# A change to a kernel

A Trainium2 kernel in raw Bass. Each change is traced through the code before it is run; then its result is given, and at the end why.

## The inputs

The reference program's inputs, by name, type and shape:

~~~text
x: float32 [128, 32, 128]
ctx_1024: float32 [128, 257, 128]
mask_BxS2_bk0: bool [128, 257]
mask_Bx1x1xS2_if1: int32 [128, 1, 1, 257]
L0_xattn_g1: float32 [128]
L0_xattn_b1: float32 [128]
L0_xattn_g2: float32 [128]
L0_xattn_b2: float32 [128]
L0_xattn_Wq: float32 [128, 1024]
L0_xattn_Wkv: float32 [128, 2048]
L0_xattn_Wout: float32 [1024, 128]
L0_attn_W_in: float32 [128, 128]
L0_attn_b_in: float32 [128]
L0_attn_W_gate: float32 [128, 128]
L0_attn_b_gate: float32 [128]
L0_attn_forget_lambda: float32 [128]
L0_ffn_w_gate: float32 [384, 128]
L0_ffn_w_up: float32 [384, 128]
L0_ffn_w_down: float32 [128, 384]
L1_xattn_W_q: float32 [128, 128]
L1_xattn_b_q: float32 [128]
L1_xattn_W_k: float32 [128, 128]
L1_xattn_b_k: float32 [128]
L1_xattn_W_v: float32 [128, 128]
L1_xattn_b_v: float32 [128]
L1_xattn_W_o: float32 [128, 128]
L1_xattn_b_o: float32 [128]
L1_attn_W_qkv: float32 [128, 384]
L1_attn_b_qkv: float32 [384]
L1_attn_W_proj: float32 [128, 128]
L1_attn_b_proj: float32 [128]
L1_ffn_gate_w: float32 [16, 128]
L1_ffn_w_gate_up: float32 [16, 128, 128]
L1_ffn_w_down: float32 [16, 64, 128]
L1_ffn_shared_w_gate: float32 [352, 128]
L1_ffn_shared_w_up: float32 [352, 128]
L1_ffn_shared_w_down: float32 [128, 352]
L1_ffn_shared_gate_w: float32 [1, 128]
~~~

## The kernel

This version passes the check below. Parts that the changes do not touch are left out, as marked.

~~~python
from contextlib import ExitStack
import numpy as np
import concourse.bass as bass
from concourse import mybir
F32 = mybir.dt.float32
BF16 = mybir.dt.bfloat16
F32R = mybir.dt.float32r
U8 = mybir.dt.uint8
I32 = mybir.dt.int32
ALU = mybir.AluOpType
ACT = mybir.ActivationFunctionType
AX = mybir.AxisListType
ds = bass.ds
P = 128
B, L, D = 128, 32, 128
N_CTX = 257
TOK = B * L
TILES = TOK // P
BPT = P // L
CH = 512
CHUNKS = TOK // CH
# ... lines 22 to 24 left out
GROUPS = 4
# ... lines 26 to 32 left out
NEG0 = 3e38
# ... lines 34 to 49 left out
def ln_stats(k, stack, name, extra=None):
# ... lines 51 to 54 left out
    mean, rstd, twice = tile("mean"), tile("rstd"), tile("twice")
# ... lines 56 to 95 left out
        def _(act):
            for n, root in enumerate((rstd,) if extra is None else (rstd, twice)):
                act.wait_ge(inv_ready, n + 1)
                nc.scalar.activation(root[:], inv[:], ACT.Sqrt).then_inc(root_ready, 1)
    return (mean, rstd) if extra is None else (mean, rstd, twice)
def layer_norm_T(k, name, yT):
    nc = k.nc
    with ExitStack() as stack:
        mean, rstd = ln_stats(k, stack, name)
        z = stack.enter_context(nc.sbuf_tensor(f"{name}_z", [P, 2, 4, D], F32))
        bank = [stack.enter_context(nc.psum_tensor(f"{name}_ps{u}", [P, CH], F32)) for u in range(2)]
        z_ready, turned, copied = k.sem(f"{name}_z_ready"), k.sem(f"{name}_turned"), k.sem(f"{name}_copied")
        with nc.Block() as block:
            @block.vector
            def _(dve):
                with dve.Fori(0, CHUNKS // 4) as g:
                    for i in range(4):
                        c, u = g * 4 + i, i % 2
                        dve.wait_ge(turned, c + 1)
                        for j in range(4):
                            t = c * 4 + j
                            last = nc.vector.tensor_scalar(z[:, u, j, :], k.x[:, ds(t * D, D)], mean[:, ds(t, 1)],
                                                           rstd[:, ds(t, 1)], ALU.subtract, ALU.mult)
                        last.then_inc(z_ready, 1)
            @block.tensor
            def _(pe):
                pe.sem_inc(turned, 2)
                with pe.Fori(0, CHUNKS // 4) as g:
                    for i in range(4):
                        c, u = g * 4 + i, i % 2
                        pe.wait_ge(z_ready, c + 1)
                        pe.wait_ge(copied, c + 1)
                        for j in range(4):
                            last = nc.tensor.transpose(bank[u][:, j * P:(j + 1) * P], z[:, u, j, :], k.ident[:])
                        last.then_inc(turned, 1)
            @block.scalar
            def _(act):
                act.sem_inc(copied, 2)
                with act.Fori(0, CHUNKS // 4) as g:
                    for i in range(4):
                        c, u = g * 4 + i, i % 2
                        act.wait_ge(turned, c + 3)
                        nc.scalar.activation(yT[:, ds(c * CH, CH)], bank[u][:], ACT.Copy).then_inc(copied, 1)
                act.wait_ge(copied, CHUNKS + 2)
def key_order(cols, kt):
    return cols.rearrange("p (j t c) -> p t c j", j=KEY_STEP, t=2)[:, kt]
def setup(k, io):
    nc = k.nc
    keep = k.keep
    sb = lambda name, shape, dt=F32: keep.enter_context(nc.sbuf_tensor(name, shape, dt))
    k.x = sb("x", [P, TILES * D])
    k.stats = sb("stats", [P, TILES + 1, 6])
    k.ident = sb("ident", [P, P])
# ... lines 149 to 151 left out
    k.zero = sb("zero", [P, 1])
# ... lines 153 to 161 left out
    k.bo, k.bproj = sb("bo", [P, D]), sb("bproj", [P, D])
    k.w_in, k.w_gate = sb("w_inT", [P, P]), sb("w_gateT", [P, P])
    k.wq1, k.wk1, k.wv1, k.wo1 = (sb(n, [P, P]) for n in ("wq1T", "wk1T", "wv1T", "wo1T"))
# ... lines 165 to 170 left out
    (k.b_in, k.b_gate, k.lam, k.bq1, k.bk1, k.bv1, k.bq2, k.bk2, k.bv2, k.g2c, k.b2c, k.shg) = (
        k.cols[:, j:j + 1] for j in range(ROWS))
    k.xattn0_weights = ExitStack()
    k.A, k.U = (k.xattn0_weights.enter_context(nc.sbuf_tensor(n, [P, H, P], F32)) for n in ("A", "U"))
    with ExitStack() as stack:
# ... lines 176 to 192 left out
        turned, copied = k.sem("weights_turned"), k.sem("weights_copied")
# ... lines 194 to 260 left out
            def _(sp):
                sp.dma_start(k.x[:].rearrange("p (t d) -> p t d", d=D),
                             io["x"].rearrange("(t b) l d -> (b l) t d", b=BPT)).then_inc(x_loaded, 16)
                for dst, src in first[1::2]:
                    sp.dma_start(dst, src).then_inc(first_loaded, 16)
                for dst, src in by_sync:
                    sp.dma_start(dst, src).then_inc(loaded, 16)
                sp.wait_ge(mask_ready, 2)
                sp.dma_start(k.keep0, m0b[:]).then_inc(mask_stored, 16)
                sp.dma_start(k.keep1, m1b[:]).then_inc(mask_stored, 16)
                sp.wait_ge(mask_stored, 32)
# ... lines 272 to 323 left out
            def _(act):
                for dst, src in first[0::2]:
                    act.dma_start(dst, src).then_inc(first_loaded, 16)
                for n in range(len(groups)):
                    act.wait_ge(turned, n + 1)
                    nc.scalar.activation(*filled(n), ACT.Copy).then_inc(copied, 1)
                act.wait_ge(copied, len(groups))
# ... lines 331 to 352 left out
def wait(eng, sem, count):
    if not isinstance(count, int) or count > 0:
        eng.wait_ge(sem, count)
# ... lines 356 to 358 left out
def run_steps(eng, step, lead, lag=0, rest=8):
    for s in range(-lead, 8):
        step(s // 8, s % 8)
    with eng.Fori(1, (B - rest) // 8) as g:
        for j in range(8):
            step(g, j)
    for s in range(B - rest, B + lag):
        step(s // 8, s % 8)
def live(g, j, ahead, n=B):
    return not isinstance(g, int) or 0 <= 8 * g + j + ahead < n
def xattn0_inputs(k, io, stack):
    nc = k.nc
    k.latT = stack.enter_context(nc.sbuf_tensor("latT", [P, TOK], F32))
    k.tailT = stack.enter_context(nc.sbuf_tensor("tailT", [P, B], F32))
    with ExitStack() as st:
        z2 = st.enter_context(nc.sbuf_tensor("lat_z2", [P, 2, 4, D], F32))
        lat = st.enter_context(nc.sbuf_tensor("lat_affine", [P, 2, 4, D], F32))
        tail = st.enter_context(nc.sbuf_tensor("ctx_tail_affine", [P, 2, D], F32))
        bank = [st.enter_context(nc.psum_tensor(f"lat_ps{u}", [P, CH], F32)) for u in range(2)]
        tail_ps = st.enter_context(nc.psum_tensor("lat_ps_tail", [P, P], F32))
        z2_ready, z2_act, turned, copied = k.sem("lat_z2_ready"), k.sem("lat_z2_act"), k.sem("lat_turned"), k.sem("lat_copied")
        offset, offset_ready = st.enter_context(nc.sbuf_tensor("lat_offset", [P, TILES], F32)), k.sem("lat_offset_ready")
        scaled, affine_ready, stored = k.sem("lat_scaled"), k.sem("lat_affine_ready"), [k.sem(f"lat_stored{u}") for u in range(2)]
        tail_z, tail_scaled, tail_turned, tail_stored = (k.sem(f"ctx_tail_{n}") for n in ("z", "scaled", "turned", "stored"))
        spread = lambda a: a[:].unsqueeze(1).broadcast_to([P, 4, D])
        k.latents_stored = [(tail_stored, 16)] + [(sem, 16 * CHUNKS // 2 + 16) for sem in stored]
        mean, rstd, twice = ln_stats(k, st, "lat_ln", k.ctx_tail[:])
# ... lines 386 to 408 left out
            def _(pool):
                pool.wait_ge(tail_z, 1)
                nc.gpsimd.tensor_tensor(tail[:, 0, :], tail[:, 0, :], k.g1[:], ALU.mult).then_inc(tail_scaled, 1)
                pool.wait_ge(tail_scaled, 1)
                nc.gpsimd.tensor_tensor(tail[:, 1, :], tail[:, 0, :], k.b1[:], ALU.add).then_inc(tail_scaled, 1)
                with pool.Fori(0, CHUNKS // 2) as g:
                    c = g * 2
                    for u in range(2):
                        pool.wait_ge(scaled, c + (u + 1))
                        nc.gpsimd.tensor_tensor(lat[:, u], lat[:, u], spread(k.b2), ALU.add).then_inc(affine_ready, 1)
# ... lines 419 to 458 left out
            def _(sp):
                for u in range(2):
                    sp.sem_inc(stored[u], 16)
                with sp.Fori(0, CHUNKS // 2) as g:
                    c = g * 2
                    for u in range(2):
                        sp.wait_ge(affine_ready, c + (u + 1))
                        sp.dma_start(k.lat_dram[ds((c + u) * CH, CH), :].rearrange("(t p) d -> p t d", p=P),
                                     lat[:, u]).then_inc(stored[u], 16)
                sp.wait_ge(tail_scaled, 2)
                sp.dma_start(k.ctx_tail_dram, tail[:, 1, :]).then_inc(tail_stored, 16)
def xattn0(k, io):
    nc = k.nc
    with ExitStack() as stack:
        xattn0_inputs(k, io, stack)
        sb = lambda name, shape, dt=F32: stack.enter_context(nc.sbuf_tensor(name, shape, dt))
        psum = lambda name: stack.enter_context(nc.psum_tensor(name, [P, CH], F32))
        sem = k.sem
        raw = sb("a_raw", [P, 4, 2, D])
        stats, mv = sb("a_stats", [P, 2, 2, 6]), sb("a_mv", [P, 2, 2, 2])
        var, rstd = sb("a_var", [P, 2, 2]), sb("a_rstd", [P, 2, 2])
        z = sb("a_z", [P, 2, 2, D])
        xn = sb("a_xn", [P, 8, 2, D])
        tail = sb("a_tail", [P, 8, D])
        xnT = sb("a_xnT", [P, 2, 8, even(KEYS0)], F32R)
        kept = sb("a_kept", [P, 2, BPT, N_CTX], BF16)
        bias = sb("a_bias", [P, 8, KEYS0])
# ... lines 486 to 493 left out
        score_ps = [psum(f"a_score{grp}") for grp in range(GROUPS)]
        out_ps = stack.enter_context(nc.psum_tensor("a_out", [P, 2, CH], F32))
        ctx_ps, q_ps = psum("a_ctx"), psum("a_q")
# ... lines 497 to 499 left out
        tail_loaded = [sem(f"a_tail_loaded{u}") for u in range(2)]
        stats_ready, mv_ready, var_ready, rstd_ready = sem("a_stats_ready"), sem("a_mv_ready"), sem("a_var_ready"), sem("a_rstd_ready")
        z_ready, scaled, xn_ready = sem("a_z_ready"), sem("a_scaled"), sem("a_xn_ready")
        ctx_turned, xnT_hi, xnT_ready, keys_hi, keys_ready = (sem(f"a_{n}") for n in ("ctx_turned", "xnT_hi", "xnT_ready", "tile_keys_hi", "tile_keys_ready"))
# ... lines 504 to 510 left out
        LEAD, LAG = 7, 1
# ... lines 512 to 520 left out
        with nc.Block() as block:
            @block.sync
            def _(sp):
                def load_raw(g, j):
                    sp.dma_start(raw[:, j % 4], io["ctx_1024"][ds(g * 8 + j, 1), 0:2 * P, :].rearrange(
                        "b (p t) d -> p (b t) d", t=2)).then_inc(raw_loaded[j % 4], 16)
# ... lines 527 to 562 left out
            def _(pool):
# ... lines 564 to 570 left out
                def step(g, j):
# ... lines 572 to 584 left out
                    if b == 2 and live(g, j, 6):
                        slots = slice(4 * u, 4 * u + 4)
# ... lines 587 to 775 left out
def rglru0(k, io):
    nc = k.nc
    with ExitStack() as stack:
        sb = lambda name, shape: stack.enter_context(nc.sbuf_tensor(name, shape, F32))
        psum = lambda name: stack.enter_context(nc.psum_tensor(name, [P, CH], F32))
        sem = k.sem
        yT = sb("r_yT", [P, TOK])
        mean, rstd = ln_stats(k, stack, "r_ln")
        z = stack.enter_context(nc.sbuf_tensor("r_ln_z", [P, 2, 4, D], F32))
        ln_ps = [psum("r_ln0"), psum("r_ln1")]
        z_ready, ln_turned, ln_copied = sem("r_ln_z_ready"), sem("r_ln_turned"), sem("r_ln_copied")
# ... lines 787 to 865 left out
            def _(pool):
                nc.gpsimd.memset(one[:], 1.0).then_inc(one_ready, 1)
                pool.sem_inc(rooted, 2)
                with pool.Fori(0, CHUNKS // 2) as g:
                    c = g * 2
                    for u in range(2):
                        a = alpha[:, ds((c + u) * CH, CH)]
                        pool.wait_ge(rooted, c + (u + 1))
                        nc.gpsimd.tensor_tensor(square[:, u], a, a, ALU.mult).then_inc(squared, 1)
                        pool.wait_ge(scanned, c + (u + 1))
                        nc.gpsimd.tensor_tensor(drive[:, u], gate_in[:, ds((c + u) * CH, CH)], yT[:, ds((c + u) * CH, CH)], ALU.mult)\
                            .then_inc(drive_ready, 1)
            @block.scalar
            def _(act):
                act.wait_ge(one_ready, 1)
                with act.Fori(0, CHUNKS // 2) as g:
                    c = g * 2
                    for u in range(2):
                        act.wait_ge(squared, c + (u + 1))
                        act.wait_ge(scanned, c + (u + 1))
                        nc.scalar.activation(beta[:, u], square[:, u], ACT.Identity, bias=one[:], scale=-1.0).then_inc(beta_ready, 1)
                        act.wait_ge(beta_ready, c + (u + 1))
                        nc.scalar.activation(beta[:, u], beta[:, u], ACT.Sqrt, bias=k.tiny[:]).then_inc(rooted, 1)
# ... lines 889 to 924 left out
            def _(pe):
                pe.sem_inc(turned, 2)
                with pe.Fori(0, CHUNKS // 2) as g:
                    c = g * 2
                    for u in range(2):
                        pe.wait_ge(scanned, c + (u + 3))
                        pe.wait_ge(added, c + 1)
                        for j in range(4):
                            last = nc.tensor.transpose(hT_ps[u][:, j * P:(j + 1) * P], h[:, u, j * P:(j + 1) * P], k.ident[:])
                        last.then_inc(turned, 1)
def tensor_scale(k, name, stack, maxima, factor=None):
# ... lines 936 to 964 left out
            def _(pe):
                pe.wait_ge(chain, 2)
                for t in range(n):
                    last = nc.tensor.transpose(rows_ps[:, t * P:(t + 1) * P], rows[:, t, :], k.ident[:])
                last.then_inc(turned, 1)
    return [(q[:, 2, t:t + 1], q[:, 3, t:t + 1]) for t in range(n)]
def ffn0(k, io):
    nc = k.nc
    with ExitStack() as stack:
        sb = lambda name, shape: stack.enter_context(nc.sbuf_tensor(name, shape, F32))
        sem = k.sem
        yT = sb("f_yT", [P, TOK])
# ... lines 977 to 984 left out
        with ExitStack() as st:
# ... lines 986 to 991 left out
            copied = {"up": sem("f_up_copied"), "gate": sem("f_gate_copied")}
# ... lines 993 to 1049 left out
                def _(pool):
                    with pool.Fori(0, CHUNKS) as c:
                        cols = ds(c * CH, CH)
                        wait_apart(k, pool, y_hi, c + 1)
                        nc.gpsimd.tensor_tensor(y[:, LO, cols], yT[:, cols], y[:, HI, cols], ALU.subtract).then_inc(y_lo, 1)
                @block.tensor
                def _(pe):
                    pe.wait_ge(w_lo, 2)
                    with pe.Fori(0, CHUNKS) as c:
                        pe.wait_ge(y_lo, c + 1)
                        for n, t, ps, w in sides:
                            for j in range(FB0):
                                pe.wait_ge(copied[n], c * FB0 + (j + 1))
                                for p, (a, b) in enumerate(PASSES):
                                    last = nc.tensor.matmul(ps[j][:], w[:, a, j * P:(j + 1) * P], y[:, b, ds(c * CH, CH)],
                                                            start=(p == 0), stop=(p == len(PASSES) - 1))
                                last.then_inc(done[n], 1)
# ... lines 1067 to 1076 left out
                def step(n, u):
                    static = isinstance(n, int)
                    if not static or n + 2 < ITEMS:
                        nc.scalar.activation(item(all_gate, n + 2), item(all_gate, n + 2), ACT.Identity, bias=k.rne[:], scale=gate_inv)\
                            .then_inc(g_scaled, 1)
                    if not static or n >= 0:
                        if not static or n >= 3:
                            act.wait_ge(gs_ready, n - 2)
                        wait_apart(k, act, g_ready, n + 1)
                        nc.scalar.activation(part[:, u, :], item(all_gate, n), ACT.Sigmoid, scale=gate_step).then_inc(sig_ready, 1)
# ... lines 1087 to 1094 left out
            def _(pool):
                with pool.Fori(0, ITEMS) as n:
                    wait_apart(k, pool, g_scaled, n + 1)
                    nc.gpsimd.tensor_tensor(item(all_gate, n), item(all_gate, n), k.minus_rne[:].broadcast_to([P, W]), ALU.add)\
                        .then_inc(g_ready, 1)
# ... lines 1100 to 1128 left out
        with nc.Block() as block:
            @block.scalar
            def _(act):
                with act.Fori(0, ITEMS // 2) as g:
                    for u in range(2):
                        n = g * 2 + u
                        nc.scalar.activation(item(all_up, n), item(all_up, n), ACT.Identity, bias=k.rne[:], scale=up_inv).then_inc(up_scaled, 1)
                        nc.scalar.activation(item(all_gate, n), item(all_gate, n), ACT.Identity, bias=k.rne[:], scale=gs_inv)\
                            .then_inc(gs_scaled, 1)
            @block.gpsimd
            def _(pool):
                with pool.Fori(0, ITEMS // 2) as g:
                    for u in range(2):
                        n = g * 2 + u
                        wait_apart(k, pool, up_scaled, n + 1)
                        nc.gpsimd.tensor_tensor(item(all_up, n), item(all_up, n), k.minus_rne[:].broadcast_to([P, W]), ALU.add)\
                            .then_inc(up_ready, 1)
# ... lines 1146 to 1167 left out
        down_ps, turn_ps = ([stack.enter_context(nc.psum_tensor(f"f_{n}{u}", [P, CH], F32)) for u in range(2)] for n in ("down", "turn"))
        x_stats_ready, o_scaled, o_quantised, down_done, down_copied, turned, added = (
            sem(f"f_{n}") for n in ("x_stats_ready", "o_scaled", "o_quantised", "down_done", "down_copied", "turned", "added"))
        with nc.Block() as block:
            @block.scalar
            def _(act):
                def scale_o(c):
                    o = up[:, :, ds(c * CH, CH)]
                    nc.scalar.activation(o, o, ACT.Identity, bias=k.rne[:], scale=o_inv).then_inc(o_scaled, 1)
                def two_chunks(c, more):
                    for u in range(2):
# ... lines 1179 to 1182 left out
                        nc.scalar.activation(part[:, u, 0:CH], down_ps[u][:], ACT.Copy).then_inc(down_copied, 1)
# ... lines 1184 to 1215 left out
            def _(pe):
# ... lines 1217 to 1223 left out
                with pe.Fori(0, CHUNKS // 2) as g:
# ... lines 1225 to 1227 left out
                    for u in range(2):
                        pe.wait_ge(down_copied, c + (u + 2))
                        pe.wait_ge(added, c + 1)
                        for j in range(4):
                            last = nc.tensor.transpose(turn_ps[u][:, j * P:(j + 1) * P], part[:, u, j * P:(j + 1) * P], k.ident[:])
                        last.then_inc(turned, 1)
def xattn1(k, io):
    nc = k.nc
    sem = k.sem
    with ExitStack() as stack:
# ... lines 1238 to 1319 stand in the diff
        kept = sb("b_kept", [P, 2, BPT, N_CTX], BF16)
        bias = sb("b_bias", [P, 8, N_CTX])
        v_rows = sb("b_v_rows", [P, 2, BPT, D])
        qbd = sb("b_qbd", [P, 2, BPT, HG, L])
        kT = sb("b_kT", [P, 8, N_CTX])
        v = sb("b_v", [P, 8, 2, D])
        neg = sb("b_neg", [P, 2, GROUPS, N_CTX])
        nmax = sb("b_nmax", [P, 2, GROUPS])
        prob = sb("b_prob", [P, 4, GROUPS, N_CTX])
        rsum, rinv = sb("b_rsum", [P, 8, GROUPS]), sb("b_rinv", [P, 8, GROUPS])
        blocks, probT = sb("b_blocks", [P, 2, KEY_STEP, 2, 2, GROUPS, L]), sb("b_probT", [P, 2, 4, 2, 2, GROUPS, L])
        last_part = sb("b_last_part", [P, 8, D])
        weight = sb("b_weight", [P, 2, D])
        own = sb("b_own", [P, 2, HG, BPT, L])
        psum = lambda name: stack.enter_context(nc.psum_tensor(name, [P, CH], F32))
# ... lines 1335 to 1340 stand in the diff
        in_turned, in_copied, keys_ready, q_ready = sem("b_in_turned"), sem("b_in_copied"), sem("b_tile_keys_ready"), sem("b_q_ready")
        k_done, k_ready, v_done, v_ready = (sem(f"b_{n}") for n in ("k_done", "k_ready", "v_done", "v_ready"))
        scored, masked, exped, rinv_ready = (sem(f"b_{n}") for n in ("scored", "masked", "exped", "rinv_ready"))
        blocks_ready, probT_loaded = sem("b_blocks_ready"), [sem(f"b_probT_loaded{u}") for u in range(2)]
        out_ready, weight_ready, last_ready, own_ready, proj_ready, x_added = (
# ... lines 1346 to 1351 stand in the diff
            return j // 2 % 2
        def pair_loads(g, j):
            return (g * 2 + (j // 4 + 1)) * 64
        with nc.Block() as block:
            @block.sync
            def _(sp):
                def load_raw(first, slot):
                    sp.dma_start(raw[:, slot:slot + 2].rearrange("p b t d -> p b (t d)"), io["ctx_1024"][ds(first, 2), 0:2 * P, :].rearrange(
                        "b (p t) d -> p b (t d)", t=2)).then_inc(raw_loaded[slot // 2], 16)
                def load_kept(t, u):
                    sp.dma_start(kept[:, u], k.keep1[ds(t * BPT, BPT), :].unsqueeze(0).broadcast_to([P, BPT, N_CTX]))\
                        .then_inc(kept_loaded[u], 16)
                def load_v_rows(t, u):
                    sp.dma_start(v_rows[:, u], k.v_tail_dram[ds(t * BPT, BPT), :].unsqueeze(0).broadcast_to([P, BPT, D]))\
# ... lines 1366 to 1373 left out
                def step(g, j):
                    s, t, u, b = g * 8 + j, tile_of(g, j), j // 4, j % 4
                    if j % 2 == 0 and live(g, j, 10):
                        wait(sp, in_turned, s + 4)
                        load_raw(g * 8 + (j + 10), (j + 10) % 8)
                    if j % 2 == 1 and live(g, j, 4):
                        spread_pair(g, j)
                    if b == 1 and live(g, j, 15):
                        wait(sp, keys_ready, t + 3)
                        load_kept(t + 4, u)
# ... lines 1384 to 1403 stand in the diff
                        ALU.mult).then_inc(q_ready, 1)
                def step(g, j):
                    s, t, u, b = g * 8 + j, tile_of(g, j), j // 4, j % 4
                    if live(g, j, 1):
                        pool.wait_ge(rinv_ready, s + 2)
                        wait(pool, out_ready, s)
                        nc.gpsimd.tensor_tensor(weight[:, (j + 1) % 2].rearrange("p (g f) -> p g f", g=GROUPS),
                                                k.own_value[:].rearrange("p (g f) -> p g f", g=GROUPS),
                                                rinv[:, (j + 1) % 8, :].unsqueeze(2).broadcast_to([P, GROUPS, L]), ALU.mult).then_inc(weight_ready, 1)
                    if live(g, j, 4):
# ... lines 1414 to 1417 left out
                        nc.gpsimd.tensor_tensor(last_part[:, (j + 4) % 8].rearrange("p (g f) -> p g f", g=GROUPS),
                                                v_rows[:, rows, n].rearrange("p (g f) -> p g f", g=GROUPS),
                                                prob[:, n, :, N_CTX - 1:N_CTX].broadcast_to([P, GROUPS, L]), ALU.mult).then_inc(last_ready, 1)
                    if b == 0 and live(g, j, 8):
                        wait(pool, scored, (t + 1) * BPT)
                        queries(t + 2, u)
                    if b == 3 and live(g, j, 9):
# ... lines 1425 to 1434 stand in the diff
                def mask(g, j, grp):
                    s, n, par = g * 8 + j, (j + 5) % 8, (j + 1) % 2
                    if grp == 0:
                        if n % 4 == 0:
                            dve.wait_ge(keys_ready, tile_of(g, j, 5) + 1)
# ... lines 1440 to 1442 left out
                    nc.vector.tensor_tensor_reduce(
                        out=neg[:, par, grp, :], in0=score_ps[grp][:, 0:N_CTX], in1=bias[:, n, :], scale=-DH1 ** -0.5,
# ... lines 1445 to 1452 left out
                def step(g, j):
                    s, t, u, b = g * 8 + j, tile_of(g, j), j // 4, j % 4
                    if live(g, j, -1):
# ... lines 1456 to 1459 left out
                        nc.vector.tensor_tensor(own[:, (j - 1) // 4 % 2, :, (j - 1) % 4, :], out_ps[:, 0:P].rearrange("p (h l) -> p h l", l=L),
# ... lines 1461 to 1471 left out
                        tile_stats(k, t - 1).then_inc(x_stats_ready, 1)
                    if live(g, j, 4):
                        n = (j + 4) % 8
                        dve.wait_ge(exped, (s + 5) * 4)
# ... lines 1476 to 1481 stand in the diff
            def _(act):
                def exp(g, j, grp):
                    s, par = g * 8 + j, (j + 1) % 2
                    act.wait_ge(masked, s * 4 + (21 + grp))
                    nc.scalar.activation(prob[:, (j + 5) % 4, grp, :], neg[:, par, grp, :], ACT.Exp, bias=nmax[:, par, grp:grp + 1],
# ... lines 1487 to 1495 left out
                def copy_keys(g, j):
                    if live(g, j, 6):
                        act.wait_ge(k_done, g * 8 + j + 7)
                        nc.scalar.activation(kT[:, (j + 6) % 8, 0:2 * P], k_ps[:, 0:2 * P], ACT.Identity, bias=k.bk1).then_inc(k_ready, 1)
                def copy_values(g, j):
                    if live(g, j, 6):
                        act.wait_ge(v_done, g * 8 + j + 7)
                        nc.scalar.activation(v[:, (j + 6) % 8], v_ps[:, 0:2 * P].rearrange("p (t d) -> p t d", d=D), ACT.Copy)\
                            .then_inc(v_ready, 1)
                def step(g, j):
# ... lines 1506 to 1508 left out
                    if live(g, j, 7) or live(g, j, 0):
                        first = W0 if live(g, j, 0) else C0
                        end = C0 + 2 * P if live(g, j, 7) else C0
                        act.wait_ge(in_turned, s + 8)
                        nc.scalar.activation(turned_in[:, (j + 7) % 8, first:end], in_ps[:, first:end], ACT.Copy).then_inc(in_copied, 1)
# ... lines 1514 to 1520 stand in the diff
                    s, n, tile = g * 8 + j, (j + 5) % 4, (j + 5) // 4 % 2
                    pe.wait_ge(k_ready, s + 6)
                    if n == 0:
                        pe.wait_ge(q_ready, tile_of(g, j, 5) + 1)
                        pe.wait_ge(keys_ready, tile_of(g, j, 5) + 1)
# ... lines 1526 to 1528 left out
                    for grp in range(GROUPS):
                        rows = slice(grp * 32, grp * 32 + 32)
                        last = nc.tensor.matmul(score_ps[grp][:, 0:N_CTX], qbd[rows, tile, n], kT[rows, (j + 5) % 8, :], start=True, stop=True)
                    last.then_inc(scored, 1)
                def values(g, j, kt):
                    if kt == 0:
                        pe.wait_ge(probT_loaded[pair_slot(j)], pair_loads(g, j))
                    for grp in range(GROUPS):
                        rows = slice(grp * 32, grp * 32 + 32)
                        last = nc.tensor.matmul(out_ps[rows, 0:P], v[:, j, kt, rows], probT[:, pair_slot(j), :, j % 2, kt, grp, :],
                                                start=False, stop=(kt == 1), skip_group_check=True)
                    return last
                def step(g, j):
# ... lines 1542 to 1545 left out
                    if live(g, j, 6):
# ... lines 1547 to 1549 left out
                        nc.tensor.matmul(k_ps[:, 0:2 * P].rearrange("p (j t c) -> p t c j", j=KEY_STEP, t=2), k.wk1[:], turned_in[:, n, C0:C0 + 2 * P],
                                         start=True, stop=True).then_inc(k_done, 1)
# ... lines 1552 to 1562 left out
                    if b == 0 and live(g, j, -1):
                        pe.wait_ge(own_ready, s)
                        for h in range(HG):
                            last = nc.tensor.matmul(proj_ps, own[:, 1 - u, h].rearrange("p b l -> p (b l)"), k.wo1[:],
                                                    start=(h == 0), stop=(h == HG - 1))
                        last.then_inc(proj_ready, 1)
                    if here:
                        wait(pe, own_ready, s)
                        pe.wait_ge(last_ready, s + 1)
                        nc.tensor.matmul(out_ps[:, 0:P], last_part[:, j % 8], k.ident[:], is_transpose=True, start=True, stop=False,
                                         skip_group_check=True)
                    if live(g, j, 6):
                        n = (j + 6) % 8
                        wait(pe, v_ready, s + 6)
                        for kt in range(2):
                            last = nc.tensor.matmul(v_ps[:, kt * D:(kt + 1) * D], turned_in[:, n, C0 + kt * P:C0 + (kt + 1) * P], k.wv1[:],
                                                    start=True, stop=True)
                        last.then_inc(v_done, 1)
# ... lines 1581 to 1587 stand in the diff
    with eng.Fori(1, TILES // 4 - 2) as g:
        for u in range(4):
            step(g, u)
    for t in range(TILES - 8, TILES + lag):
        step(t // 4, t % 4)
def live_tile(g, u, ahead):
    return not isinstance(g, int) or 0 <= 4 * g + u + ahead < TILES
def attn1(k, io):
    nc = k.nc
    sem = k.sem
    POOL_HEADS = 12
    split, loads = moe_weights(k, io)
    with ExitStack() as stack:
        sb = lambda name, shape, dt=F32: stack.enter_context(nc.sbuf_tensor(name, shape, dt))
        psum = lambda name: stack.enter_context(nc.psum_tensor(name, [P, CH], F32))
        w_raw = sb("m_w_raw", [P, 3, E_N * E_FF])
        mean, rstd = ln_stats(k, stack, "s_ln")
# ... lines 1605 to 1612 left out
        y_ps, qk_ps, v_ps, turn_ps, out_ps, proj_ps = (psum(f"s_{n}_ps") for n in ("y", "qk", "v", "turn", "out", "proj"))
        score_ps = [psum("s_score0"), psum("s_score1")]
        rows_ready, z_ready, y_turned, y_ready, qk_done, q_ready, keys_ready, spread_pool, spread_act, v_done, v_ready, biased = (
            sem(f"s_{n}") for n in ("rows_ready", "z_ready", "y_turned", "y_ready", "qk_done", "q_ready", "keys_ready", "spread_pool",
# ... lines 1617 to 1623 left out
        LEAD, LAG = 5, 2
        row_wide = lambda a, n: a.unsqueeze(2).broadcast_to([P, H, n])
        with nc.Block() as block:
            @block.sync
            def _(sp):
                for target, source in loads:
                    sp.dma_start(target(w_raw), source).then_inc(w_loaded, 16)
                sp.wait_ge(w_loaded, 16 * len(loads))
            @block.gpsimd
            def _(pool):
                def step(g, u):
                    t = g * 4 + u
                    if live_tile(g, u, 2):
                        n = u % 2
                        wait(pool, keys_ready, t + 3)
# ... lines 1639 to 1644 left out
                    if live_tile(g, u, 4):
                        xt = k.x[:, ds((t + 4) * D, D)]
                        wait(pool, z_ready, t + 5)
                        nc.gpsimd.tensor_tensor(xt, xt, k.bproj[:], ALU.add).then_inc(biased, 1)
                run_tiles(pool, step, LEAD, LAG)
                for n, (halves, w) in enumerate(split):
                    pool.wait_ge(w_hi, n + 1)
                    nc.gpsimd.tensor_tensor(halves(LO), w(w_raw), halves(HI), ALU.subtract).then_inc(w_lo, 1)
                pool.wait_ge(w_lo, len(split))
            @block.vector
            def _(dve):
                def step(g, u):
                    t = g * 4 + u
                    if live_tile(g, u, 1):
# ... lines 1659 to 1664 left out
                        nc.vector.tensor_tensor(shifted[:, n], scores, row_wide(rmax[:], L), ALU.subtract).then_inc(shift_ready, 1)
# ... lines 1666 to 1670 left out
                    if live_tile(g, u, 5):
                        wait(dve, y_turned, t + 4)
                        nc.vector.tensor_scalar(z[:, (u + 1) % 2], k.x[:, ds((t + 5) * D, D)], mean[:, ds(t + 5, 1)],
                                                rstd[:, ds(t + 5, 1)], ALU.subtract, ALU.mult).then_inc(z_ready, 1)
                    if live_tile(g, u, 3):
                        dve.wait_ge(v_done, t + 4)
                        nc.vector.tensor_tensor(v[:, (u + 3) % 4], v_ps[:].rearrange("p (b d) -> p b d", d=D),
                                                k.own_value[:].unsqueeze(1).broadcast_to([P, BPT, D]), ALU.mult).then_inc(v_ready, 1)
# ... lines 1679 to 1694 left out
                nc.vector.tensor_copy(query_row[:].rearrange("p (b l) -> p b l", l=L),
                                      k.ident[0:L, 0:L].unsqueeze(1).broadcast_to([L, BPT, L])).then_inc(rows_ready, 1)
                nc.vector.tensor_copy(mask_row[:], k.fenwick[0:L, :].unsqueeze(1).broadcast_to([L, H, L])).then_inc(rows_ready, 1)
# ... lines 1698 to 1700 left out
            def _(act):
                def step(g, u):
                    t = g * 4 + u
                    if live_tile(g, u, 4):
                        act.wait_ge(y_turned, t + 5)
                        nc.scalar.activation(y[:, u], y_ps[:, 0:P].rearrange("p (b l) -> p b l", l=L).unsqueeze(2).broadcast_to([P, BPT, HG, L]),
                                             ACT.Copy).then_inc(y_ready, 1)
                    if live_tile(g, u, 2):
                        n = u % 2
                        act.wait_ge(keys_ready, t + 3)
# ... lines 1711 to 1715 left out
                    if live_tile(g, u, 0):
                        act.wait_ge(turned, t + 1)
                        nc.scalar.activation(probT[:].rearrange("p g q -> p (g q)"), turn_ps[:], ACT.Copy).then_inc(probT_ready, 1)
                    if live_tile(g, u, 1):
# ... lines 1720 to 1722 left out
                        nc.scalar.activation(expd[:, n], shifted[:, n], ACT.Exp, scale=DH1 ** -0.5).then_inc(exped, 1)
                    if live_tile(g, u, 3):
# ... lines 1725 to 1728 left out
                        nc.scalar.activation(q[:, n], qk_ps[:, 0:P], ACT.Identity, bias=k.bq2).then_inc(q_ready, 1)
                        nc.scalar.activation(keys[:, n], qk_ps[:, P:2 * P], ACT.Identity, bias=k.bk2).then_inc(keys_ready, 1)
                    if live_tile(g, u, -1):
                        act.wait_ge(out_turned, t)
                        nc.scalar.activation(oT[:], proj_ps[:, 0:P], ACT.Identity, bias=k.bv2).then_inc(oT_ready, 1)
                    if isinstance(g, int) and (-1 <= t < 4 or TILES - 8 <= t < TILES - 3):
                        n = t + 1 if t < 4 else t - (TILES - 8) + 5
                        act.wait_ge(w_loaded, 16 * len(loads))
                        nc.scalar.activation(split[n][0](HI), split[n][1](w_raw), ACT.Copy).then_inc(w_hi, 1)
                run_tiles(act, step, LEAD, LAG)
            @block.tensor
            def _(pe):
                def step(g, u):
                    t = g * 4 + u
                    if live_tile(g, u, 4):
                        pe.wait_ge(z_ready, t + 5)
# ... lines 1745 to 1798 left out
        last = nc.tensor.matmul(out, w(a), x(b), start=(start and n == 0), stop=(stop and n == len(PASSES) - 1))
# ... lines 1800 to 1805 left out
    last = SH_BLOCKS[2][1]
# ... lines 1807 to 1819 left out
def moe1(k, io):
    nc = k.nc
    sem = k.sem
# ... lines 1823 to 1825 left out
    GRP = CH // P
# ... lines 1827 to 1829 left out
    with ExitStack() as stack:
        sb = lambda name, shape, dt=F32: stack.enter_context(nc.sbuf_tensor(name, shape, dt))
        mean, rstd = ln_stats(k, stack, "m_ln")
        z, yT = sb("m_z", [P, 2, GRP, D]), sb("m_yT", [P, 2, CH])
# ... lines 1834 to 1842 left out
        psum = lambda name: stack.enter_context(nc.psum_tensor(name, [P, CH], F32))
        act_in, mul_in = ([psum(f"m_{n}{u}") for u in range(2)] for n in ("g", "h"))
        gated_ps, expert_ps, shared_ps, turn_ps = (psum(f"m_{n}") for n in ("gated", "expert", "shared", "turn"))
        ln_ps, token_ps = (expert_ps, shared_ps), (gated_ps, turn_ps)
# ... lines 1847 to 1850 left out
        z_act, z_dve, z_turned, copied, y_hi, y_lo, routed, gathered, offset_ready, comb_zeroed = (
# ... lines 1852 to 2027 left out
            def _(pool):
                def step(g, i):
                    n, c, j = place(g, i)
                    u = i % 2
                    if after(g, i, 1):
                        r1 = rows((j - 1) % ITEMS)
                        h = hidden[slot(i - 1)]
                        pool.wait_ge(hi_ready, n)
                        nc.gpsimd.tensor_tensor(h[0:r1, LO, :], full[0:r1, 1 - u, :], h[0:r1, HI, :], ALU.subtract).then_inc(lo_ready, 1)
                nc.gpsimd.memset(comb[:], 0.0).then_inc(comb_zeroed, 1)
                run(pool, step)
# ... lines 2039 to 2160 left out
def build(nc, io, out):
# ... lines 2162 to 2165 left out
    def sem(name):
        k.in_use.append(nc.alloc_semaphore(name=name))
        return k.in_use[-1]
    k.sem = sem
# ... lines 2170 to 2174 left out
    k.v_tail_dram = nc.dram_tensor("ctx_tail_values", [B, D], F32, kind="Internal").ap()
# ... lines 2176 to 2191 left out
        def _(sp):
            sp.dma_start(out.rearrange("(t b) l d -> (b l) t d", b=BPT),
                         k.x[:].rearrange("p (t d) -> p t d", d=D)).then_inc(stored, 16)
            sp.wait_ge(stored, 16)
# ... lines 2196 to 2209 left out
        step = 1
# ... lines 2211 to 2223 left out
    arrays, io = {}, {}
# ... lines 2225 to 2229 left out
        io[name] = nc.dram_tensor(f"in_{name}", a.shape, _mybir.dt.from_np(a.dtype), kind="ExternalInput").ap()
# ... lines 2231 to 2234 left out
~~~

## The check

Each version is built for the chip and then run in the instruction-level simulator with its race detector on. The run must end, and the outputs must be finite and agree with the reference within bounds. A version can fail by a data race, a semaphore race, a deadlock, NaN or inf, wrong values, a read of memory that it has not written, or a refusal by the build. The simulator fills memory that was never written with NaN and refuses most reads of bytes that still belong to an earlier tile. The race detector takes semaphore waits and drains, with what follows from them, as order. Queue order serves between TensorE's matmuls and transposes, except in the row-tile case below; on another engine it does not order a compute instruction's write after an earlier compute instruction's read, whatever the distance. It also counts as data races, when nothing orders them, two engines on one PSUM bank and 32-partition quadrant, reads included; two matmuls from different row tiles of one tiling mode into one bank and quadrant; and two Pool instructions in which different Q7 cores both read or both write the same 16 partitions, the cores being counted from each operand's start partition. A wait on an engine's compute instruction covers its earlier compute instructions. Most reads of SBUF or PSUM bytes last written under another tensor's name are refused, padding included.

## Change 1, to the kernel above

~~~diff
--- before.py
+++ after.py
@@ -1238,82 +1238,15 @@
         sb = lambda name, shape, dt=F32: stack.enter_context(nc.sbuf_tensor(name, shape, dt))
         q_all = sb("b_q", [P, TOK])
         k_tail = sb("b_k_tail", [P, B])
-        with ExitStack() as st:
-            yT = st.enter_context(nc.sbuf_tensor("b_yT", [P, TOK], F32))
-            mean, rstd = ln_stats(k, st, "b_ln")
-            z = st.enter_context(nc.sbuf_tensor("b_ln_z", [P, 2, 4, D], F32))
-            ln_ps = [st.enter_context(nc.psum_tensor(f"b_ln_ps{u}", [P, CH], F32)) for u in range(2)]
-            z_ready, ln_turned, ln_copied = sem("b_ln_z_ready"), sem("b_ln_turned"), sem("b_ln_copied")
-            tail, v_tail = (st.enter_context(nc.sbuf_tensor(n, [B, D], F32)) for n in ("b_tail", "b_v_tail"))
-            q_ps = [st.enter_context(nc.psum_tensor(f"b_q_ps{u}", [P, CH], F32)) for u in range(2)]
-            tail_ps, v_ps, bv_ps = (st.enter_context(nc.psum_tensor(n, [P, P], F32)) for n in ("b_tail_ps", "b_v_tail_ps", "b_bv_ps"))
-            tailT = st.enter_context(nc.sbuf_tensor("b_tailT", [P, B], F32))
-            bv = st.enter_context(nc.sbuf_tensor("b_bv", [P, P], F32))
-            projected, copied, tail_loaded, tail_turned, tail_ready, v_done, v_copied, v_stored, bv_ready, bv_done, bo_ready, k_done, k_copied = (
-                sem(f"b_pre_{n}") for n in ("projected", "copied", "tail_loaded", "tail_turned", "tail_ready", "v_done",
-                                            "v_copied", "v_stored", "bv_ready", "bv_done", "bo_ready", "k_done", "k_copied"))
-            with nc.Block() as block:
-                @block.sync
-                def _(sp):
-                    sp.dma_start(tail[:], io["ctx_1024"][:, N_CTX - 1, :]).then_inc(tail_loaded, 16)
-                    sp.wait_ge(v_copied, 1)
-                    sp.dma_start(k.v_tail_dram, v_tail[:]).then_inc(v_stored, 16)
-                    sp.wait_ge(v_stored, 16)
-                @block.tensor
-                def _(pe):
-                    def queries(c):
-                        pe.wait_ge(ln_copied, c + 1)
-                        wait(pe, copied, c - 1)
-                        nc.tensor.matmul(q_ps[c % 2][:], k.wq1[:], yT[:, c * CH:(c + 1) * CH], start=True, stop=True).then_inc(projected, 1)
-                    for c in range(CHUNKS):
-                        pe.wait_ge(z_ready, c + 1)
-                        wait(pe, ln_copied, c - 1)
-                        for j in range(4):
-                            last = nc.tensor.transpose(ln_ps[c % 2][:, j * P:(j + 1) * P], z[:, c % 2, j, :], k.ident[:])
-                        last.then_inc(ln_turned, 1)
-                        if c > 0:
-                            queries(c - 1)
-                        if c == 4:
-                            pe.wait_ge(tail_loaded, 16)
-                            nc.tensor.transpose(tail_ps[:], tail[:], k.ident[:]).then_inc(tail_turned, 1)
-                            pe.wait_ge(bv_ready, 1)
-                            nc.tensor.matmul(bv_ps[:], bv[:], k.wo1[:], start=True, stop=True).then_inc(bv_done, 1)
-                    pe.wait_ge(tail_ready, 1)
-                    nc.tensor.matmul(v_ps[:], tailT[:], k.wv1[:], start=True, stop=True).then_inc(v_done, 1)
-                    nc.tensor.matmul(tail_ps[:], k.wk1[:], tailT[:], start=True, stop=True).then_inc(k_done, 1)
-                    queries(CHUNKS - 1)
-                @block.scalar
-                def _(act):
-                    def queries(c):
-                        act.wait_ge(projected, c + 1)
-                        nc.scalar.activation(q_all[:, c * CH:(c + 1) * CH], q_ps[c % 2][:], ACT.Identity, bias=k.bq1).then_inc(copied, 1)
-                    for c in range(CHUNKS):
-                        act.wait_ge(ln_turned, c + 1)
-                        nc.scalar.activation(yT[:, c * CH:(c + 1) * CH], ln_ps[c % 2][:], ACT.Copy).then_inc(ln_copied, 1)
-                        if c > 0:
-                            queries(c - 1)
-                    queries(CHUNKS - 1)
-                    act.wait_ge(copied, CHUNKS)
-                @block.vector
-                def _(dve):
-                    nc.vector.tensor_copy(bv[:], k.bv1.broadcast_to([P, P])).then_inc(bv_ready, 1)
-                    for c in range(CHUNKS):
-                        wait(dve, ln_turned, c - 1)
-                        for j in range(4):
-                            t = c * 4 + j
-                            last = nc.vector.tensor_scalar(z[:, c % 2, j, :], k.x[:, t * D:(t + 1) * D], mean[:, t:t + 1],
-                                                           rstd[:, t:t + 1], ALU.subtract, ALU.mult)
-                        last.then_inc(z_ready, 1)
-                    dve.wait_ge(tail_turned, 1)
-                    nc.vector.tensor_copy(tailT[:], tail_ps[:]).then_inc(tail_ready, 1)
-                    dve.wait_ge(v_done, 1)
-                    nc.vector.tensor_copy(v_tail[:], v_ps[:]).then_inc(v_copied, 1)
-                    dve.wait_ge(bv_done, 1)
-                    nc.vector.tensor_tensor(k.bo[:], bv_ps[:], k.bo[:], ALU.add).then_inc(bo_ready, 1)
-                    dve.wait_ge(k_done, 1)
-                    nc.vector.tensor_scalar(k_tail[:], tail_ps[:], k.bk1, None, ALU.add).then_inc(k_copied, 1)
-                    dve.wait_ge(bo_ready, 1)
-                    dve.wait_ge(k_copied, 1)
+        mean, rstd = ln_stats(k, stack, "b_ln")
+        z, yT = sb("b_ln_z", [P, 2, 4, D]), sb("b_yT", [P, 2, CH])
+        tail, v_tail = sb("b_tail", [B, D]), sb("b_v_tail", [B, D])
+        tailT, bv = sb("b_tailT", [P, B]), sb("b_bv", [P, P])
+        first_exp = sb("b_first_exp", [P, 1])
+        z_ready, ln_turned, ln_copied = sem("b_ln_z_ready"), sem("b_ln_turned"), sem("b_ln_copied")
+        projected, copied, tail_loaded, tail_turned, tail_ready, v_copied, v_stored, bv_ready, bv_done, bo_ready, k_copied = (
+            sem(f"b_pre_{n}") for n in ("projected", "copied", "tail_loaded", "tail_turned", "tail_ready",
+                                        "v_copied", "v_stored", "bv_ready", "bv_done", "bo_ready", "k_copied"))
         raw = sb("b_raw", [P, 8, 2, D])
         W0, C0 = 0, P
         turned_in = sb("b_turned_in", [P, 8, 3 * P])
@@ -1335,6 +1268,8 @@
         score_ps = [psum(f"b_score{g}") for g in range(GROUPS)]
         k_ps, v_ps = psum("b_k"), psum("b_v_ps")
         out_ps, in_ps = psum("b_out"), psum("b_in")
+        ln_ps, q_ps = score_ps[0:2], score_ps[2:4]
+        tail_ps, tail_v_ps, bv_ps = (out_ps[:, n * P:(n + 1) * P] for n in range(3))
         proj_ps = score_ps[GROUPS - 1][:, 3 * P:4 * P]
         raw_loaded = [sem(f"b_raw_loaded{j}") for j in range(4)]
         kept_loaded, v_rows_loaded = ([sem(f"b_{n}_loaded{u}") for u in range(2)] for n in ("kept", "v_rows"))
@@ -1346,6 +1281,7 @@
             sem(f"b_{n}") for n in ("out_ready", "weight_ready", "last_ready", "own_ready", "proj_ready", "x_added"))
         x_stats_ready, biased = sem("b_x_stats_ready"), sem("b_biased")
         LEAD, LAG, REST = 7, 1, 16
+        EARLY = {5: 1, 7: 2}
         def tile_of(g, j, ahead=0):
             return g * 2 + (j + ahead) // 4
         def pair_slot(j):
@@ -1384,20 +1320,26 @@
                     if b == 0 and live(g, j, 8):
                         wait(sp, last_ready, (t + 1) * BPT)
                         load_v_rows(t + 2, u)
+                sp.dma_start(tail[:], io["ctx_1024"][:, N_CTX - 1, :]).then_inc(tail_loaded, 16)
+                load_raw(0, 0)
                 load_kept(0, 0)
+                load_raw(2, 2)
                 load_kept(1, 1)
-                load_raw(0, 0)
-                load_raw(2, 2)
+                sp.wait_ge(v_copied, 1)
+                sp.dma_start(k.v_tail_dram, v_tail[:]).then_inc(v_stored, 16)
+                sp.wait_ge(v_stored, 16)
                 load_v_rows(0, 0)
                 run_steps(sp, step, LEAD, 0, REST)
             @block.gpsimd
             def _(pool):
                 def keys(t, u, loads):
                     slots = slice(4 * u, 4 * u + 4)
-                    nc.gpsimd.tensor_copy(kT[:, slots, N_CTX - 1:N_CTX], k_tail[:, ds(t * BPT, BPT)].unsqueeze(2))
                     wait_apart(k, pool, kept_loaded[u], loads * 16)
-                    nc.gpsimd.tensor_scalar(bias[:, slots, :], kept[:, u], NEG0, -NEG0, ALU.mult, ALU.add).then_inc(keys_ready, 1)
+                    nc.gpsimd.tensor_scalar(bias[:, slots, :], kept[:, u], NEG0, -NEG0, ALU.mult, ALU.add)
+                    pool.wait_ge(k_copied, 1)
+                    nc.gpsimd.tensor_copy(kT[:, slots, N_CTX - 1:N_CTX], k_tail[:, ds(t * BPT, BPT)].unsqueeze(2)).then_inc(keys_ready, 1)
                 def queries(t, u):
+                    pool.wait_ge(copied, t // 4 + 1 if isinstance(t, int) else CHUNKS)
                     nc.gpsimd.tensor_tensor(
                         qbd[:, u], q_all[:, ds(t * P, P)].rearrange("p (b l) -> p b l", l=L).unsqueeze(2).broadcast_to([P, BPT, HG, L]),
                         k.head_in_group4[:].rearrange("p (b h) -> p b h", h=HG).unsqueeze(3).broadcast_to([P, BPT, HG, L]),
@@ -1425,10 +1367,12 @@
                         wait(pool, masked, (t + 2) * BPT * GROUPS)
                         keys(t + 3, 1 - u, g + ((u + 3) // 2 + 1))
                     if b == 2 and live(g, j, 0):
+                        pool.wait_ge(bo_ready, 1)
+                        pool.wait_ge(z_ready, CHUNKS)
                         xt = k.x[:, ds(t * D, D)]
                         nc.gpsimd.tensor_tensor(xt, xt, k.bo[:], ALU.add).then_inc(biased, 1)
+                queries(0, 0)
                 keys(0, 0, 1)
-                queries(0, 0)
                 run_steps(pool, step, LEAD, LAG, REST)
             @block.vector
             def _(dve):
@@ -1476,6 +1420,22 @@
                         wait(dve, weight_ready, s - 3)
                         nc.vector.reciprocal(rinv[:, n, :], rsum[:, n, :]).then_inc(rinv_ready, 1)
                         turn_blocks(g, j)
+                nc.vector.tensor_copy(bv[:], k.bv1.broadcast_to([P, P])).then_inc(bv_ready, 1)
+                for c in range(CHUNKS):
+                    wait(dve, ln_turned, c - 1)
+                    for j in range(4):
+                        t = c * 4 + j
+                        last = nc.vector.tensor_scalar(z[:, c % 2, j, :], k.x[:, t * D:(t + 1) * D], mean[:, t:t + 1],
+                                                       rstd[:, t:t + 1], ALU.subtract, ALU.mult)
+                    last.then_inc(z_ready, 1)
+                    if c == 4:
+                        dve.wait_ge(tail_turned, 1)
+                        nc.vector.tensor_copy(tailT[:], tail_ps).then_inc(tail_ready, 1)
+                    if c == 6:
+                        dve.wait_ge(bv_done, 1)
+                        nc.vector.tensor_copy(v_tail[:], tail_v_ps).then_inc(v_copied, 1)
+                        nc.vector.tensor_scalar(k_tail[:], tail_ps, k.bk1, None, ALU.add).then_inc(k_copied, 1)
+                        nc.vector.tensor_tensor(k.bo[:], bv_ps, k.bo[:], ALU.add).then_inc(bo_ready, 1)
                 run_steps(dve, step, LEAD, LAG, REST)
                 dve.wait_ge(x_stats_ready, TILES)
             @block.scalar
@@ -1514,7 +1474,20 @@
                     exps(g, j, (1,))
                     copy_values(g, j)
                     exps(g, j, (2, 3))
-                run_steps(act, step, LEAD, LAG, REST)
+                def queries(c):
+                    act.wait_ge(projected, c + 1)
+                    nc.scalar.activation(q_all[:, c * CH:(c + 1) * CH], q_ps[c % 2][:], ACT.Identity, bias=k.bq1).then_inc(copied, 1)
+                nc.scalar.activation(first_exp[:], k.zero[:], ACT.Exp)
+                for c in range(CHUNKS):
+                    act.wait_ge(ln_turned, c + 1)
+                    wait(act, projected, c - 1)
+                    nc.scalar.activation(yT[:, c % 2, :], ln_ps[c % 2][:], ACT.Copy).then_inc(ln_copied, 1)
+                    if c > 0:
+                        queries(c - 1)
+                    if c in EARLY:
+                        step(-1, EARLY[c])
+                queries(CHUNKS - 1)
+                run_steps(act, step, LEAD - len(EARLY), LAG, REST)
             @block.tensor
             def _(pe):
                 def score(g, j):
@@ -1581,7 +1554,32 @@
                     if here:
                         values(g, j, 0)
                         values(g, j, 1).then_inc(out_ready, 1)
-                run_steps(pe, step, LEAD, LAG, REST)
+                def queries(c):
+                    pe.wait_ge(ln_copied, c + 1)
+                    wait(pe, copied, c - 1)
+                    nc.tensor.matmul(q_ps[c % 2][:], k.wq1[:], yT[:, c % 2, :], start=True, stop=True).then_inc(projected, 1)
+                for c in range(CHUNKS):
+                    pe.wait_ge(z_ready, c + 1)
+                    wait(pe, ln_copied, c - 1)
+                    for j in range(4):
+                        last = nc.tensor.transpose(ln_ps[c % 2][:, j * P:(j + 1) * P], z[:, c % 2, j, :], k.ident[:])
+                    last.then_inc(ln_turned, 1)
+                    if c > 0:
+                        queries(c - 1)
+                    if c == 3:
+                        pe.wait_ge(tail_loaded, 16)
+                        nc.tensor.transpose(tail_ps, tail[:], k.ident[:]).then_inc(tail_turned, 1)
+                    if c == 5:
+                        pe.wait_ge(tail_ready, 1)
+                        nc.tensor.matmul(tail_v_ps, tailT[:], k.wv1[:], start=True, stop=True)
+                        nc.tensor.matmul(tail_ps, k.wk1[:], tailT[:], start=True, stop=True)
+                        pe.wait_ge(bv_ready, 1)
+                        nc.tensor.matmul(bv_ps, bv[:], k.wo1[:], start=True, stop=True).then_inc(bv_done, 1)
+                    if c in EARLY:
+                        step(-1, EARLY[c])
+                queries(CHUNKS - 1)
+                pe.wait_ge(copied, CHUNKS)
+                run_steps(pe, step, LEAD - len(EARLY), LAG, REST)
 def run_tiles(eng, step, lead, lag):
     for t in range(-lead, 4):
         step(t // 4, t % 4)
~~~

### Trace

1. Hunks, in order.
 - Set-up: the inner `ExitStack` with its own block is deleted. `b_ln_z`, a two-slot `b_yT`, `b_tail`, `b_v_tail`, `b_tailT`, `b_bv` and `b_first_exp` now live in the outer stack. The `pre` semaphores `v_done` and `k_done` go.
 - PSUM: `ln_ps, q_ps = score_ps[0:2], score_ps[2:4]`; `tail_ps`, `tail_v_ps`, `bv_ps` are columns 0..383 of `out_ps`.
 - `EARLY = {5: 1, 7: 2}`.
 - Sync: tail load, reordered first loads, `v_copied`/`v_stored` waits before `load_v_rows(0, 0)`.
 - Pool: `keys` writes bias first and kT second; `queries` waits on `copied`; the x update waits on `bo_ready` and `z_ready`; the first two calls swap.
 - Vector, scalar, tensor: the old preamble loops precede `run_steps`, two steps being interleaved on scalar and tensor.

2. Space. Four score banks, `k_ps`, `v_ps`, `out_ps`, `in_ps` make 8 PSUM banks, the limit, and the aliases add none. SBUF growth over the main phase is 4096 (z) + 4096 (yT) + 4*512 + 4 bytes plus the small `ln_stats` tiles, about 11 KB. The printed xattn1 tiles come to roughly 140 KB, with a 16 KB `x`. The whole total cannot be formed from what is printed; nothing points to the limit.

3. Do names collide? `k_done`, `v_done`, `v_ps` now mean only the main ones, and the preamble uses `bv_done` and `tail_v_ps`. `tail_ps` is already an AP and is used without `[:]`. `queries` is local to each engine function. `first_exp` is written from `k.zero`, which exists since setup, and is never read by a printed line.

4. z ring. Vector at c waits `ln_turned >= c - 1`: c=2 rewrites slot 0 after turn 0, c=7 needs 6. PE at c waits `z_ready >= c + 1`. Both directions are ordered.

5. ln banks. PE at c=2 writes score_ps[0] after `ln_copied >= 1`; c=7 writes score_ps[1] after 6. Scalar reads after `ln_turned >= c + 1`. Only one engine is in a bank at a time.

6. yT now has two slots. Can scalar overwrite slot 0 at c=2 before `queries(0)` has read it? `wait(act, projected, c - 1)` asks for 1, which is matmul 0 done. At c=7 it asks for 6, which is matmul 5, the last user of slot 1. PE reads after `ln_copied >= c + 1`.

7. q banks. PE `queries(2)` waits `copied >= 1`, the read of score_ps[2]; `queries(7)` waits for 6. Scalar reads after `projected >= c + 1`.

8. The out_ps columns share one bank. PE turns the tail at c=3; vector reads after `tail_turned` at c=4. PE rewrites the bank at c=5 only after `tail_ready`. The increment on the bv matmul covers the earlier two, so vector's three reads at c=6 come after all PE writes. Each matmul is a lone `start=True`; the PSUM page of the Trainium skill says that clears bits, not data, so the neighbours' columns survive.

9. Who orders the first main write of out_ps after vector's c=6 reads? At s=0 `wait(pe, own_ready, s)` asks for 0 and is skipped. PE also waits `last_ready >= 1`. Pool's `last_part` reads prob, and the act function's `exp` writes prob after `masked >= 1`, a vector instruction issued after the c=6 reads. Pool's wait for exp is among lines left out. A printed route also exists: PE's score waits `keys_ready`, whose pool copy waited `k_copied`, covering the `v_tail` and `k_tail` reads but not bv_ps. For the bv read, PE needs a later vector instruction; prob cannot be valid for pool without `exped`, so the chain holds if the passing code's read is ordered.

10. Score banks handed to the main phase. PE runs `queries(7)` (`ln_copied >= 8`, so scalar has finished both ln banks) and then `pe.wait_ge(copied, CHUNKS)`, so q banks are read out. The row-tiled scores start at s=-5, after that.

11. Early steps. LEAD is 7, so the first steps are s=-7 = (-1,1) and s=-6 = (-1,2), exactly `EARLY`; `LEAD - len(EARLY)` = 5 resumes at s=-5. At s=-7 only `live(.,7)` is true: in_ps. At s=-6, 7 and 6 are live: in_ps, k_ps, v_ps. Score and exp reach ahead 5 (`s*4 + 21` is 1 at s=-5), so no early step touches score_ps. Part of PE's step is left out; its printed part agrees.

12. Deadlock, tried by hand.
 - PE c=3: tail load, first on sync. Vector c=4 waits for that turn. PE c=5 waits `tail_ready` from vector c=4 and `bv_ready` from vector's first instruction.
 - PE c=5 then turns raw 0, loaded by `load_raw(0, 0)` without a wait. Scalar c=5 does `queries(4)` (PE issued it earlier) and then waits `in_turned >= 1`.
 - Vector c=6 waits `bv_done` from PE c=5; its own z_ready 7 was issued first, so PE c=6 is not held.
 - PE c=7: `queries(6)`, k, raw 1 (same pair), then v. Scalar c=7 has copied yT and run `queries(6)` before its step. PE `queries(7)` needs `ln_copied` 8 and `copied` 6, both earlier on scalar.
 - Sync stops at `v_copied` until vector c=6, which needs only loads already issued. Pool's `keys(0, 0, 1)` needs `k_copied` from vector c=6. Sync at s=-7 waits `keys_ready >= 1`; pool reaches it without any later sync load. No cycle closes.

13. Pool `queries`. Tile t lies in chunk t//4; `copied >= t // 4 + 1` is scalar's write of that chunk: t=0,1,2,3 ask 1, t=31 asks 8. Inside the Fori t is symbolic and 8 is asked. Scalar's later writes go to other columns.

14. `keys`. `keys_ready` moved to the kT copy. Bias precedes it on Pool, and a wait on an engine's compute instruction covers its earlier compute instructions, so vector's bias reads, PE's kT reads and sync's reload of `kept` stay covered. Neither Pool instruction reads what the other writes. The `masked` wait still stands before both for reused slots.

15. x. Vector's preamble reads all of x while pool adds `bo` at b == 2. Pool waits `z_ready >= 8` and `bo_ready`, so every read is over and bo is written. Vector's later x write follows `proj_ready` or `biased`; PE waited z_ready 8 before any projection, and pool before any `biased`. The exact wait is left out, but either one orders it.

16. v_tail DRAM. The store follows `v_copied`, and the loads follow `v_stored >= 16` on the same issuer: the completion wait the DMA page requires between dependent transfers. Operands: no Pool instruction touches PSUM; vector takes one PSUM tensor each (`bv_ps` with SBUF `k.bo`).

17. Weighing. Nothing found is a fault. The riskiest access is PE's first main write into `out_ps` after the bv_ps read, closed by `pe.wait_ge(last_ready, s + 1)` through exp and `masked`. Residual risk lies in left-out waits and the unformed SBUF total. The forecast is a pass.

Verdict before the run: it passes the check (chance of passing: 83 in 100).

### Result

The version passed the check. It also gave the right result on a Trainium2 chip.

## Why change 1 passed

A near version failed with a data race:

~~~text
PsumBankConflict: PSUM bank conflict (core 0): DVE READ(b_out) and the earlier PE WRITE(b_out) both use PSUM bank 6, partitions 0-31, and nothing orders them: the earlier instruction is PE instruction #4049 and engine DVE is only synchronized with PE instructions through #4047.
Prior Instruction I-8725 :  PE Matmult wait:S[b_pre_bv_ready]>=1 out=[dt.float32@b_out_set+256:[[512, 128], [1, 128]]] in=[dt.float32@wo1T_set:[[128, 128], [1, 128]], dt.float32@b_bv_set:[[128, 128], [1, 128]]] start_tensor_calc=True stop_tensor_calc=True tile_size=(128, 128) tile_position=(0, 0)  update:S[b_pre_bv_done]++1
[cut]
~~~

From that version to this one (the hunks that bear on the fault; one other is left out):

~~~diff
--- before.py
+++ after.py
@@ -1433,9 +1433,7 @@
                         nc.vector.tensor_copy(tailT[:], tail_ps).then_inc(tail_ready, 1)
                     if c == 6:
-                        dve.wait_ge(tail_v_done, 1)
+                        dve.wait_ge(bv_done, 1)
                         nc.vector.tensor_copy(v_tail[:], tail_v_ps).then_inc(v_copied, 1)
-                        dve.wait_ge(tail_k_done, 1)
                         nc.vector.tensor_scalar(k_tail[:], tail_ps, k.bk1, None, ALU.add).then_inc(k_copied, 1)
-                        dve.wait_ge(bv_done, 1)
                         nc.vector.tensor_tensor(k.bo[:], bv_ps, k.bo[:], ALU.add).then_inc(bo_ready, 1)
                 run_steps(dve, step, LEAD, LAG, REST)
@@ -1574,6 +1572,6 @@
                     if c == 5:
                         pe.wait_ge(tail_ready, 1)
-                        nc.tensor.matmul(tail_v_ps, tailT[:], k.wv1[:], start=True, stop=True).then_inc(tail_v_done, 1)
-                        nc.tensor.matmul(tail_ps, k.wk1[:], tailT[:], start=True, stop=True).then_inc(tail_k_done, 1)
+                        nc.tensor.matmul(tail_v_ps, tailT[:], k.wv1[:], start=True, stop=True)
+                        nc.tensor.matmul(tail_ps, k.wk1[:], tailT[:], start=True, stop=True)
                         pe.wait_ge(bv_ready, 1)
                         nc.tensor.matmul(bv_ps, bv[:], k.wo1[:], start=True, stop=True).then_inc(bv_done, 1)
~~~

The place where the near version broke is `out_ps`. `tail_ps`, `tail_v_ps` and `bv_ps` are different columns of one PSUM bank. At c=5 TensorE writes all three; at c=6 VectorE reads them. Disjoint columns give no protection: the check and the PSUM page both count any two engines on one bank and 32-partition quadrant.

The passing version puts `dve.wait_ge(bv_done, 1)` before the first of the three reads. `bv_done` is raised by the last of the three matmuls, and a wait covers that engine's earlier instructions, so no PE write to the bank is still open.

The near version waited `tail_v_done` before reading `tail_v_ps`, with `bv_done` only before the third read. Its message names PE #4049, the matmul waiting on `b_pre_bv_ready`, against a DVE read synchronized only through #4047. The reader's line is cut; it is likely the `v_tail` copy, since a wait on `tail_v_done` reaches only the first matmul, with `tail_ps` and `bv_ps` following it. The rule comes from the check and the message, and the PSUM page supports it: such pairs raise `PSUM_COLLISION` and corrupt reads. No chip run of the near version is shown; the passing one was right on a chip.

The trace in hindsight. Step 8 decided it: it treats the three column ranges as one bank and orders vector's three reads behind the increment on the bv matmul, the wait that the near version had only before its third read. Step 9 rests partly on left-out lines: pool's wait for exp before `last_part` is not printed, and it says so. Steps 11 and 15 also lean on left-out parts. The final step ranks the first main write into `out_ps` as riskiest, while the fault actually met was at the c=6 reads that step 8 had closed. The pass settles the unformed SBUF total and, for the simulator, the hidden wait in step 9.

To carry over. When several small PSUM results are packed into columns of one bank, check that the reader's first wait covers the last TensorE write into that bank and quadrant that does not itself wait for the read, not only the write of the columns it reads.
